# Start-up of the first FFN reordered: constants and expert weights split over finer semaphores, token groups interleaved with the first hidden tiles

A Trainium2 kernel in raw Bass, reviewed for correctness before it was run.

## The reference

~~~python
import numpy as np
import jax
import jax.numpy as jnp
def _softmax(x, axis=-1):
    return jax.nn.softmax(x, axis=axis)
def _gelu(x):
    return jax.nn.gelu(x, approximate=True)
def _silu(x):
    return jax.nn.silu(x)
def _sigmoid(x):
    return jax.nn.sigmoid(x)
def _layernorm(x, axis=-1, eps=1e-05):
    m = jnp.mean(x, axis=axis, keepdims=True)
    v = jnp.var(x, axis=axis, keepdims=True)
    return (x - m) / jnp.sqrt(v + eps)
def _scatter_add(tgt, idx, src, axis=0):
    return tgt.at[idx].add(src)
def _segment_sum(src, seg, n):
    return jax.ops.segment_sum(src, seg, n)
kernel_name = 'mk_macaron_d1_jaxref_r8_023bc1'
def setup_inputs(seed: int=0):
    np.random.seed(seed)
    _w = jnp.asarray
    def _L0_attn_setup():
        import jax, jax.numpy as jnp
        import numpy as np
        KEY_DIM = 16
        key = jax.random.key(seed)
        k1, k2, k3, k4, k5 = jax.random.split(key, 5)
        B, N, D, H, KD, VD = (2, 256, 128, 16, 16, 64)
        return {'x': jax.random.normal(k1, (B, N, D), dtype=jnp.float32), 'query_proj': jax.random.normal(k2, (H, KD, D), dtype=jnp.float32) * 0.02, 'key_proj': jax.random.normal(k3, (H, KD, D), dtype=jnp.float32) * 0.02, 'value_proj': jax.random.normal(k4, (H, VD, D), dtype=jnp.float32) * 0.02, 'output_proj': jax.random.normal(k5, (D, H, VD), dtype=jnp.float32) * 0.02}
    _L0_attn_in = _L0_attn_setup()
    def _L0_ffn_setup():
        import jax, jax.numpy as jnp
        import numpy as np
        NS, L, H = (8, 256, 128)
        M, E, K = (512, 8, 2)
        EPS = 1e-09
        key = jax.random.key(seed)
        ks = jax.random.split(key, 5)
        s = 0.02
        return {'x': jax.random.normal(ks[0], (NS, L, H), jnp.float32), 'Wr': jax.random.normal(ks[1], (H, E), jnp.float32) * s, 'br': jnp.zeros((E,), jnp.float32), 'W1': jax.random.normal(ks[2], (E, H, M), jnp.float32) * s, 'b1': jnp.zeros((E, M), jnp.float32), 'W2': jax.random.normal(ks[3], (E, M, H), jnp.float32) * s, 'b2': jnp.zeros((E, H), jnp.float32)}
    _L0_ffn_in = _L0_ffn_setup()
    _d = {'L0_attn_x': _L0_attn_in['x'], 'L0_attn_query_proj': _L0_attn_in['query_proj'], 'L0_attn_key_proj': _L0_attn_in['key_proj'], 'L0_attn_value_proj': _L0_attn_in['value_proj'], 'L0_attn_output_proj': _L0_attn_in['output_proj'], 'L0_ffn_Wr': _L0_ffn_in['Wr'], 'L0_ffn_br': _L0_ffn_in['br'], 'L0_ffn_W1': _L0_ffn_in['W1'], 'L0_ffn_b1': _L0_ffn_in['b1'], 'L0_ffn_W2': _L0_ffn_in['W2'], 'L0_ffn_b2': _L0_ffn_in['b2']}
    _x0 = _d['L0_attn_x']
    _d['L0_attn_x'] = jax.random.normal(jax.random.fold_in(jax.random.key(seed), 1), (2, 1024, 128), dtype=_x0.dtype)
    del _x0
    return _d
def reference(L0_attn_x, L0_attn_query_proj, L0_attn_key_proj, L0_attn_value_proj, L0_attn_output_proj, L0_ffn_Wr, L0_ffn_br, L0_ffn_W1, L0_ffn_b1, L0_ffn_W2, L0_ffn_b2):
    def _L0_attn_ref(x, query_proj, key_proj, value_proj, output_proj):
        import jax, jax.numpy as jnp
        import numpy as np
        KEY_DIM = 16
        q = jnp.einsum('bnd,hkd->bnhk', x, query_proj)
        k = jnp.einsum('bnd,hkd->bnhk', x, key_proj)
        v = jnp.einsum('bnd,hvd->bnhv', x, value_proj)
        sim = jnp.einsum('bnkh,bmhk->bnhm', q, k)
        scale = jnp.asarray(1.0 / np.sqrt(KEY_DIM), dtype=sim.dtype)
        attn = jax.nn.softmax(sim * scale, axis=1)
        o = jnp.einsum('bnhm,bmhv->bnhv', attn, v)
        return jnp.einsum('bnhv,dhv->bnd', o, output_proj)
    def _L0_ffn_ref(x, Wr, br, W1, b1, W2, b2):
        import jax, jax.numpy as jnp
        import numpy as np
        NS, L, H = (8, 256, 128)
        M, E, K = (512, 8, 2)
        EPS = 1e-09
        ns, seq, h = x.shape
        flat = x.reshape(-1, h)
        logits = flat @ Wr + br
        probs = jax.nn.softmax(logits, axis=-1)
        vals, idx = jax.lax.top_k(probs, K)
        w = vals / (jnp.sum(vals, axis=-1, keepdims=True) + EPS)
        out_acc = jnp.zeros_like(flat)
        weight_acc = jnp.zeros((flat.shape[0],), flat.dtype)
        for e in range(E):
            we = jnp.sum(w * (idx == e), axis=-1)
            hmid = jax.nn.gelu(flat @ W1[e] + b1[e], approximate=False)
            y = hmid @ W2[e] + b2[e]
            out_acc = out_acc + we[:, None] * y
            weight_acc = weight_acc + we
        out = out_acc / (weight_acc[:, None] + EPS)
        return out.reshape(ns, seq, h)
    x = L0_attn_x
    x = x + 0.5 * _L0_ffn_ref(_layernorm(x, axis=-1), L0_ffn_Wr, L0_ffn_br, L0_ffn_W1, L0_ffn_b1, L0_ffn_W2, L0_ffn_b2)
    x = x + _L0_attn_ref(_layernorm(x, axis=-1), L0_attn_query_proj, L0_attn_key_proj, L0_attn_value_proj, L0_attn_output_proj)
    x = x + 0.5 * _L0_ffn_ref(_layernorm(x, axis=-1), L0_ffn_Wr, L0_ffn_br, L0_ffn_W1, L0_ffn_b1, L0_ffn_W2, L0_ffn_b2)
    return x
_drawn_inputs = setup_inputs
def setup_inputs(seed=0):
    import zlib
    import numpy as np
    out = dict(_drawn_inputs(seed))
    spreads = {'L0_ffn_br': (0.0, 0.1), 'L0_ffn_b1': (0.0, 0.469), 'L0_ffn_b2': (0.0, 0.1)}
    factors = {'L0_attn_query_proj': 8.0,
     'L0_attn_key_proj': 8.0,
     'L0_attn_value_proj': 8.0,
     'L0_attn_output_proj': 8.0}
    for name, (base, spread) in spreads.items():
        noise = np.random.default_rng([zlib.crc32(name.encode()), seed]).standard_normal(out[name].shape)
        drawn = base * np.exp(spread * noise) if base else spread * noise
        out[name] = jnp.asarray(drawn.astype(out[name].dtype))
    for name, factor in factors.items():
        out[name] = (out[name] * factor).astype(out[name].dtype)
    return out
~~~

## The kernel before

This version passed the check below.

Parts that the change does not touch are left out, as marked.

~~~python
import concourse.bass as bass
from concourse import mybir
from contextlib import ExitStack
F32 = mybir.dt.float32
F32R = mybir.dt.float32r
ALU = mybir.AluOpType
ACT = mybir.ActivationFunctionType
AX = mybir.AxisListType
P = 128
D = 128
B, N = 2, 1024
TOK = B * N
NT = TOK // P
GR = TOK // 512
TPG = NT // GR
E, M = 8, 512
MC = M // P
H, KD, VD = 16, 16, 64
MT = N // P
NP = H // 2
PAIRS = B * NP
STEPS = PAIRS * MT
ERING, VRING, SLOTS = 8, 4, 3
LEAD = 5
WARM = 4
LN_EPS = 1e-5
EPS = 1e-9
SCALE = float(KD) ** -0.5
C_ID, C_PRI = 0, P
C_W = P + E
def macaron_kernel(nc, x, cst, wqk, wv, wo, wr, br, w1, b1, w2, b2, out):
    ctx = ExitStack()
    with ctx:
        def sem(name):
            return ctx.enter_context(nc.semaphore(name))
        def sb(name, shape, dt, stack=ctx):
            return stack.enter_context(nc.sbuf_tensor(name, shape, dt))
        ps = ctx.enter_context(nc.psum_tensor("ps", [P, 8 * 512], F32))
# ... lines 39 to 61 left out
        w2hi = sb("w2hi", [P, 2, MC * D], F32R)
        w2lo = sb("w2lo", [P, 2, MC * D], F32R)
        ffn = ExitStack()
        gb = sb("gb", [P, 2, TOK], F32, ffn)
# ... lines 66 to 83 left out
        V = sb("V", [P, NT, H * VD], F32, att)
# ... lines 85 to 102 left out
        raw = ExitStack()
        wqkraw = sb("wqkraw", [P, 4 * P], F32, raw)
        wvraw = sb("wvraw", [P, H * VD], F32, raw)
        raw.close()
        ef = sb("ef", [P, ERING, N], F32, att)
        att.close()
        qkd = nc.dram_tensor("qk_parts", [2, H, KD, 4, TOK], F32, kind="Internal").ap()
        gd = [nc.dram_tensor(f"gates{f}", [P, P], F32, kind="Internal").ap() for f in range(2)]
        x_v = x.rearrange("b n d -> (b n) d").rearrange("(g t p) d -> g p t d", g=GR, p=P)
        out_v = out.rearrange("b n d -> (b n) d").rearrange("(g t p) d -> g p t d", g=GR, p=P)
        s_x = [sem(f"s_x{g}") for g in range(GR)]
        s_cst = sem("s_cst")
        s_fill = sem("s_fill")
        s_warm = sem("s_warm")
        s_out = sem("s_out")
        class Norm:
            def __init__(self, k, src):
                self.k, self.src = k, src
                self.back = sem(f"n{k}_back")
                self.res = sem(f"n{k}_res")
                self.st = sem(f"n{k}_st")
                self.mv = sem(f"n{k}_mv")
                self.eps = sem(f"n{k}_eps")
                self.rstd = sem(f"n{k}_rstd")
                self.xn = sem(f"n{k}_xn")
                self.fwd = sem(f"n{k}_fwd")
                self.x32 = sem(f"n{k}_x32")
                self.hi = sem(f"n{k}_hi")
                self.lo = sem(f"n{k}_lo")
        norms = [Norm(0, None), Norm(1, acc), Norm(2, None), Norm(3, acc)]
        Y_BANKS = (4, 6, 7, 5)
        def back_bank(n, g):
            return 4 if n.k == 2 else (4, 6, 0, 1)[g]
        def forward_bank(n, g):
            return (4, 3, 3, 3)[g] if n.k == 1 else 6 + g % 2
        def back_pe(pe, n, g):
            F = ffns[n.k // 2]
            pe.wait_ge(F.acc, A0 + GR * (E - 2) + g + 1)
            for t in range(TPG):
                at = (g * TPG + t) * P
                last = nc.tensor.transpose(bank(back_bank(n, g))[:, t * P:(t + 1) * P], n.src[:, at:at + P], ident)
            last.then_inc(n.back, 1)
        def residual_dve(dve, n, g):
            dve.wait_ge(n.back, g - 1 if n.k == 2 else g + 1)
            xg = xt[:, g * TPG:(g + 1) * TPG, :]
            nc.vector.tensor_tensor(xg, xg, bank(back_bank(n, g)).rearrange("p (t d) -> p t d", d=D),
                                    ALU.add).then_inc(n.res, 1)
        def forward_pe(pe, n, g):
            pe.wait_ge(n.xn, g + 1)
            if g >= 2:
                pe.wait_ge(n.lo, g if n.k == 1 else g - 1)
            elif n.k == 1:
                pe.wait_ge(n.res, g + 1)
            for t in range(TPG):
                last = nc.tensor.transpose(bank(forward_bank(n, g))[:, t * P:(t + 1) * P], xn[:, g % 2, t, :], ident)
            last.then_inc(n.fwd, 1)
        def high_act(act, n, g):
            cols = slice(g * 512, (g + 1) * 512)
            act.wait_ge(n.fwd, g + 1)
            if n.k != 1:
                nc.scalar.activation(xf[:, cols], bank(forward_bank(n, g)), ACT.Copy).then_inc(n.x32, 1)
            nc.scalar.activation(xhi[:, cols], bank(forward_bank(n, g)), ACT.Copy).then_inc(n.hi, 1)
        def rstd_pool(pool, n, g):
            r = rstd[:, g * TPG:(g + 1) * TPG]
            pool.wait_ge(n.mv, g + 1)
            nc.gpsimd.tensor_scalar(r, mv[:, g * TPG:(g + 1) * TPG, 1], LN_EPS, None, ALU.add).then_inc(n.eps, 1)
            pool.wait_ge(n.eps, g + 1)
            nc.gpsimd.tensor_tensor(r, r, mhalf[:, :], ALU.pow).then_inc(n.rstd, 1)
        def statistics_dve(dve, n, g):
            if n.k == 0:
                dve.wait_ge(s_x[g], 16)
            elif n.k == 2 and g < 2:
                dve.wait_ge(s_res, TPG * (g + 1))
            else:
                dve.wait_ge(n.res, g - 1 if n.k == 2 else g + 1)
            for t in range(g * TPG, (g + 1) * TPG):
                last = nc.vector.bn_stats(stats[:, t, :], xt[:, t, :])
# ... lines 180 to 183 left out
            last.then_inc(n.mv, 1)
        def scaled_dve(dve, n, g):
            dve.wait_ge(n.rstd, g + 1)
            if g >= 2:
                dve.wait_ge(n.fwd, g - 1)
            for t in range(TPG):
                a = g * TPG + t
                last = nc.vector.tensor_scalar(xn[:, g % 2, t, :], xt[:, a, :], mv[:, a, 0:1], rstd[:, a:a + 1],
                                               ALU.subtract, ALU.mult)
            last.then_inc(n.xn, 1)
        def low_dve(dve, n, g):
            cols = slice(g * 512, (g + 1) * 512)
            dve.wait_ge(n.hi, g + 1)
            nc.vector.tensor_tensor(xlo[:, cols], bank(forward_bank(n, g)), xhi[:, cols].bitcast(F32),
                                    ALU.subtract).then_inc(n.lo, 1)
        class Ffn:
            def __init__(self, f, n, after):
# ... lines 201 to 208 left out
                self.gTs = sem(f"f{f}_gTs")
                self.gd = sem(f"f{f}_gd")
                self.whi = sem(f"f{f}_whi")
                self.wready = sem(f"f{f}_wready")
                self.h = sem(f"f{f}_h")
                self.gelu = sem(f"f{f}_gelu")
                self.hi = sem(f"f{f}_hi")
                self.lo = sem(f"f{f}_lo")
                self.y = sem(f"f{f}_y")
                self.scaled = sem(f"f{f}_scaled")
                self.gated = sem(f"f{f}_gated")
                self.acc = sem(f"f{f}_acc")
                self.w = [sem(f"f{f}_w{u}") for u in range(2)]
                self.gb = [sem(f"f{f}_gb{u}") for u in range(2)]
                self.b1 = [sem(f"f{f}_b1{u}") for u in range(2)]
        ffns = [Ffn(0, norms[0], norms[1]), Ffn(1, norms[2], norms[3])]
        Y0 = A0 = 2
        S0 = L0 = 4
        SKEW = 3
        ACT_HI = 2
        def load_expert(q, F, e, u):
            q.dma_start(w1raw[:, u, :], w1[bass.ds(e, 1), :, :].rearrange("a p n -> (a p) n")).then_inc(F.w[u], 16)
            q.dma_start(w2raw[:, u, :], w2[bass.ds(e, 1), :, :].rearrange("a p n -> (a p) n")).then_inc(F.w[u], 16)
        def load_gates(q, F, e, u):
            src = gd[F.f].rearrange("a b -> (a b)").rearrange("(e n) -> e n", e=E)[bass.ds(e, 1), :]
            q.dma_start(gb[:, u, :], src.broadcast_to([P, TOK])).then_inc(F.gb[u], 16)
        def load_bias(q, F, e, u):
            q.dma_start(b1_sb[:, u, :], b1[bass.ds(e, 1), :, :].rearrange("a p n -> (a p) n")).then_inc(F.b1[u], 16)
        def first_weights_sync(sp, F):
            for e in range(2):
                load_expert(sp, F, e, e)
                load_bias(sp, F, e, e)
        def first_weights_act(act, F):
            act.wait_ge(F.w[0], 32)
            high_weights(F, 0)
        def first_weights_pool(pool, F):
            pool.wait_ge(F.whi, 1)
            low_weights(F, 0)
        def high_weights(F, u):
            nc.scalar.activation(w1hi[:, u, :], w1raw[:, u, :], ACT.Copy)
            nc.scalar.activation(w2hi[:, u, :], w2raw[:, u, :], ACT.Copy).then_inc(F.whi, 1)
        def low_weights(F, u):
            nc.gpsimd.tensor_tensor(w1lo[:, u, :], w1raw[:, u, :], w1hi[:, u, :].bitcast(F32), ALU.subtract)
            nc.gpsimd.tensor_tensor(w2lo[:, u, :], w2raw[:, u, :], w2hi[:, u, :].bitcast(F32),
                                    ALU.subtract).then_inc(F.wready, 1)
        def ffn_sync(sp, F):
            sp.wait_ge(F.gTs, 1)
            sp.dma_start(gd[F.f], gT[:, :]).then_inc(F.gd, 16)
            sp.wait_ge(F.gd, 16)
            for e in range(2):
                load_gates(sp, F, e, e)
            def refill(i):
                for u in range(2):
                    sp.wait_ge(F.wready, i * 2 + (u + 1))
                    load_expert(sp, F, i * 2 + (u + 2), u)
                for u in range(2):
                    sp.wait_ge(F.gelu, i * 32 + 16 * (u + 1))
                    load_bias(sp, F, i * 2 + (u + 2), u)
                    if isinstance(i, int):
                        sp.wait_ge(F.gated, (GR + 1, 2 * GR)[u])
                    else:
                        sp.wait_ge(F.scaled, i * 8 + (S0 + 4 * (u + 1)))
                    load_gates(sp, F, i * 2 + (u + 2), u)
# ... lines 272 to 279 left out
        def next_expert(i, s):
            return s % GR == 0 and not (isinstance(i, int) and i == E // 2 - 1 and s >= GR)
        def logits_pe(pe, F, g):
            pe.wait_ge(F.n.x32, g + 1)
            for t in range(g * TPG, (g + 1) * TPG):
                last = nc.tensor.matmul(bank(5)[:, t * E:(t + 1) * E], xf[:, t * P:(t + 1) * P], wr_sb[:, :],
                                        start=True, stop=True)
            last.then_inc(F.logit, 1)
        def ffn_pe(pe, F, outproj):
            n = F.n
            def hidden(i, s):
                u, tt = (s // GR) % 2, s % GR
                if tt == 0:
                    pe.wait_ge(F.wready, i * 2 + (s // GR + 1))
                if isinstance(i, int) and i == 0 and s < GR:
                    pe.wait_ge(n.lo, tt + 1)
                for mc in range(MC):
                    if not (isinstance(i, int) and i == 0 and s == 0):
                        pe.wait_ge(F.lo, i * 32 + (4 * s + mc - 3 + L0))
                    w = slice(mc * P, (mc + 1) * P)
                    cols = slice(tt * 512, (tt + 1) * 512)
                    nc.tensor.matmul(bank(mc), w1lo[:, u, w], xhi[:, cols], start=True, stop=False)
                    nc.tensor.matmul(bank(mc), w1hi[:, u, w], xlo[:, cols], start=False, stop=False)
                    nc.tensor.matmul(bank(mc), w1hi[:, u, w], xhi[:, cols], start=False, stop=True).then_inc(F.h, 1)
            def output(i, s):
                u = s // GR
                pe.wait_ge(F.scaled, i * 8 + (s + S0 - 3))
                y = bank(Y_BANKS[s % 4])
                for mc in range(MC):
                    pe.wait_ge(F.lo, i * 32 + (4 * s + mc + 1 + L0))
                    w = slice(mc * D, (mc + 1) * D)
                    nc.tensor.matmul(y, w2lo[:, u, w], hhi[:, s % 2, mc, :], start=(mc == 0), stop=False)
                    nc.tensor.matmul(y, w2hi[:, u, w], hlo[:, s % 2, mc, :], start=False, stop=False)
                    last = nc.tensor.matmul(y, w2hi[:, u, w], hhi[:, s % 2, mc, :], start=False, stop=(mc == MC - 1))
                last.then_inc(F.y, 1)
            def first():
                forward_pe(pe, n, 0)
                forward_pe(pe, n, 1)
                if outproj:
                    outproj(2)
                logits_pe(pe, F, 0)
                logits_pe(pe, F, 1)
                hidden(0, 0)
                if outproj:
                    pe.wait_ge(n.res, 1)
                    outproj(3)
                forward_pe(pe, n, 2)
                hidden(0, 1)
                if outproj:
                    pe.wait_ge(n.res, 2)
                output(0, 0)
                forward_pe(pe, n, 3)
                logits_pe(pe, F, 2)
                hidden(0, 2)
                logits_pe(pe, F, 3)
                output(0, 1)
                hidden(0, 3)
                output(0, 2)
                hidden(0, 4)
                pe.wait_ge(F.g, 1)
                nc.tensor.transpose(bank(5)[:, P:2 * P], gte[:, :, :].rearrange("p e t -> p (e t)"),
                                    ident).then_inc(F.gT, 1)
                pe.wait_ge(F.gTs, 1)
                output(0, 3)
                for s in range(4, 2 * GR):
                    hidden(0, s + 1)
                    output(0, s)
            def body(i):
                for s in range(2 * GR):
                    hidden(i, s + 1)
                    output(i, s)
            def last(i):
                for s in range(2 * GR - 1):
                    hidden(i, s + 1)
                    if s >= 2 * GR - 3:
                        back_pe(pe, F.after, s - 2 * GR + 3)
# ... lines 356 to 358 left out
        def ffn_act(act, F):
            n = F.n
            def front(i, s):
                u = s // GR % 2
                if s % GR == 0:
                    act.wait_ge(F.b1[u], i * 16 + (s // (2 * GR) + 1) * 16)
                for mc in range(MC):
                    act.wait_ge(F.h, i * 32 + (4 * s + mc + 1))
                    if mc == ACT_HI:
                        act.wait_ge(F.y, i * 8 + (s + Y0 - 1))
                    if mc >= ACT_HI:
                        nc.scalar.activation(hhi[:, s % 2, mc, :], bank(mc), ACT.Gelu, bias=b1_sb[:, u, mc:mc + 1])
                    nc.scalar.activation(bank(mc), bank(mc), ACT.Gelu,
                                         bias=b1_sb[:, u, mc:mc + 1]).then_inc(F.gelu, 1)
            def back(i, s):
                if s % GR == 0:
                    u = (s // GR + 1) % 2
                    act.wait_ge(F.y, i * 8 + (s + Y0))
                    act.wait_ge(F.w[u], (i + (s // GR + 1) // 2) * 32 + 32)
                    high_weights(F, u)
            def first():
                high_act(act, n, 0)
                high_act(act, n, 1)
                front(0, 0)
                high_act(act, n, 2)
                front(0, 1)
                back(0, 0)
                high_act(act, n, 3)
                front(0, 2)
                act.wait_ge(F.sh, 1)
                nc.scalar.activation(ex[:, :, :], pr[:, :, :], ACT.Exp).then_inc(F.ex, 1)
                for s in range(2, 2 * GR):
                    front(0, s + 1)
                    back(0, s)
                    if s == 5 and F.f == 0:
                        att_weights_act(act)
            def body(i):
                for s in range(2 * GR):
                    front(i, s + 1)
                    back(i, s)
            def last(i):
                for s in range(2 * GR - 1):
                    front(i, s + 1)
                    if s == 0:
                        back(i, s)
            ffn_units(act, first, body, last)
        def ffn_pool(pool, F):
            def add(i, s):
                tt = s % GR
                pool.wait_ge(F.scaled, i * 8 + (s + 1 + S0))
                a = acc[:, tt * 512:(tt + 1) * 512]
                nc.gpsimd.tensor_tensor(a, a, ysc[:, s % 2, :], ALU.add).then_inc(F.acc, 1)
            def weights(i, s):
                if s % GR == GR - 2:
                    pool.wait_ge(F.whi, i * 2 + (s // GR + 3))
                    low_weights(F, s // GR)
            def gate_first(tt):
                if tt == 0:
                    pool.wait_ge(F.gb[0], 16)
                pool.wait_ge(F.scaled, S0 + tt + 1)
                a = acc[:, tt * 512:(tt + 1) * 512]
                nc.gpsimd.tensor_tensor(a, a, gb[:, 0, tt * 512:(tt + 1) * 512], ALU.mult).then_inc(F.gated, 1)
            def gate_second(s):
                tt = s % GR
                if tt == 0:
                    pool.wait_ge(F.gb[1], 16)
                pool.wait_ge(F.scaled, S0 + s + 1)
                y = ysc[:, s % 2, :]
                nc.gpsimd.tensor_tensor(y, y, gb[:, 1, tt * 512:(tt + 1) * 512], ALU.mult).then_inc(F.gated, 1)
            def first():
                pool.wait_ge(F.whi, 2)
                low_weights(F, 1)
                weights(0, 2)
                gate_first(0)
# ... lines 433 to 460 left out
        def ffn_dve(dve, F):
            n = F.n
            def router():
# ... lines 464 to 479 left out
                linked()
                nc.vector.tensor_tensor(pr[:, :, :], pr[:, :, :], over(col[:, 0, :]), ALU.subtract).then_inc(F.sh, 1)
                yield
                dve.wait_ge(F.sh, 1)
# ... lines 484 to 529 left out
            def chunks(i, s, part, gates=iter(()), links=0):
                for mc in part:
                    dve.wait_ge(F.gelu, i * 32 + (4 * s + mc + 1))
                    if mc < ACT_HI:
                        nc.vector.tensor_copy(hhi[:, s % 2, mc, :], bank(mc)).then_inc(F.hi, 1)
                        for _ in range(links):
                            next(gates, None)
                        dve.wait_ge(F.hi, i * 8 * ACT_HI + (ACT_HI * s + mc + 1))
                    nc.vector.tensor_tensor(hlo[:, s % 2, mc, :], bank(mc), hhi[:, s % 2, mc, :].bitcast(F32),
                                            ALU.subtract).then_inc(F.lo, 1)
                    for _ in range(links):
                        next(gates, None)
            def front(i, s, gates=iter(()), links=0):
                dve.wait_ge(F.y, i * 8 + (s + Y0 - 1))
                chunks(i, s, range(MC), gates, links)
            def back(i, s):
                u, tt = s // GR, s % GR
                dve.wait_ge(F.y, i * 8 + (s + 1 + Y0))
                if isinstance(i, int) and i == 0:
                    into = acc[:, tt * 512:(tt + 1) * 512] if s < GR else ysc[:, s % 2, :]
                    if s >= GR + 2:
                        dve.wait_ge(F.acc, s + A0 - 1 - GR)
                    nc.vector.tensor_scalar(into, bank(Y_BANKS[s % 4]), b2_sb[:, u:u + 1], None,
                                            ALU.add).then_inc(F.scaled, 1)
                    return
                if tt == 0:
                    dve.wait_ge(F.gb[u], i * 16 + 16)
                dve.wait_ge(F.acc, i * 8 + (s + A0 - 1 - GR))
                nc.vector.scalar_tensor_tensor(ysc[:, s % 2, :], bank(Y_BANKS[s % 4]), b2_sb[:, bass.ds(i * 2 + u, 1)],
                                               gb[:, u, tt * 512:(tt + 1) * 512], ALU.add,
                                               ALU.mult).then_inc(F.scaled, 1)
            def first():
                if n.k == 0:
                    statistics_dve(dve, n, 0)
                    statistics_dve(dve, n, 1)
                    scaled_dve(dve, n, 0)
                    statistics_dve(dve, n, 2)
                    scaled_dve(dve, n, 1)
                    low_dve(dve, n, 0)
                    statistics_dve(dve, n, 3)
                    low_dve(dve, n, 1)
                    scaled_dve(dve, n, 2)
                    scaled_dve(dve, n, 3)
                    dve.wait_ge(s_cst, 64)
                    front(0, 0)
                    low_dve(dve, n, 2)
                else:
                    scaled_dve(dve, n, 0)
                    scaled_dve(dve, n, 1)
                    low_dve(dve, n, 0)
                    low_dve(dve, n, 1)
                    residual_dve(dve, n, 2)
                    statistics_dve(dve, n, 2)
                    front(0, 0)
                    scaled_dve(dve, n, 2)
                    residual_dve(dve, n, 3)
                    statistics_dve(dve, n, 3)
                    low_dve(dve, n, 2)
                    scaled_dve(dve, n, 3)
                front(0, 1)
                low_dve(dve, n, 3)
                gates = router()
                for _ in range(3):
                    next(gates)
                front(0, 2, gates, 2)
                front(0, 3, gates, 2)
                for _ in gates:
                    pass
                back(0, 0)
                back(0, 1)
                dve.wait_ge(F.gT, 1)
                nc.vector.tensor_copy(gT[:, :], bank(5)[:, P:2 * P]).then_inc(F.gTs, 1)
                front(0, 4)
                for s in range(2, 2 * GR):
                    front(0, s + SKEW)
                    back(0, s)
            def body(i):
                for s in range(2 * GR):
                    front(i, s + SKEW)
                    back(i, s)
            def last(i):
                m = F.after
                front(i, 3)
                back(i, 0)
                front(i, 4)
                back(i, 1)
                front(i, 5)
                back(i, 2)
                back(i, 3)
                back(i, 4)
                front(i, 6)
                residual_dve(dve, m, 0)
                back(i, 5)
                if m.k == 1:
                    statistics_dve(dve, m, 0)
                dve.wait_ge(F.y, i * 8 + (6 + Y0))
                chunks(i, 7, (0, 1))
                if m.k == 1:
                    scaled_dve(dve, m, 0)
                chunks(i, 7, (2, 3))
                back(i, 6)
                if m.k == 1:
                    residual_dve(dve, m, 1)
                    back(i, 7)
                    low_dve(dve, m, 0)
                    statistics_dve(dve, m, 1)
                else:
                    residual_dve(dve, m, 1)
                    back(i, 7)
                    residual_dve(dve, m, 2)
                    residual_dve(dve, m, 3)
# ... lines 641 to 663 left out
        VA, VALL = 16, 2 * NT
        UNITS = [(what, hg, g) for g in range(GR) for what in range(2) for hg in range(2)]
        PAIR_DMAS = 2
        ST = 4 * 16
        HEADS = 2 * STEPS
# ... lines 669 to 683 left out
        def att_weights_act(act):
            act.wait_ge(s_wqk, 16)
            nc.scalar.activation(wqkhi[:, :], wqkraw[:, :], ACT.Copy).then_inc(s_whi, 1)
            act.wait_ge(s_wv, 16)
            nc.scalar.activation(wvhi[:, :], wvraw[:, :], ACT.Copy).then_inc(s_whi, 1)
        def att_weights_pool(pool):
            pool.wait_ge(s_whi, 1)
            nc.gpsimd.tensor_tensor(wqklo[:, :], wqkraw[:, :], wqkhi[:, :].bitcast(F32), ALU.subtract).then_inc(s_wlo, 1)
            pool.wait_ge(s_whi, 2)
            nc.gpsimd.tensor_tensor(wvlo[:, :], wvraw[:, :], wvhi[:, :].bitcast(F32), ALU.subtract).then_inc(s_wlo, 1)
        def att_sync(sp):
            def load_pair(k):
# ... lines 696 to 726 left out
        def att_pe(pe):
# ... lines 728 to 731 left out
            def queries(u):
                what, hg, g = UNITS[u]
                pe.wait_ge(n.lo, g + 1)
                if u == 1:
                    pe.wait_ge(ffns[0].scaled, S0 + GR * E)
                if u >= 2:
                    pe.wait_ge(s_qklo, u - 1)
# ... lines 739 to 742 left out
                nc.tensor.matmul(o, wqkhi[:, w], xlo[:, cols], start=False, stop=False)
                nc.tensor.matmul(o, wqkhi[:, w], xhi[:, cols], start=False, stop=True).then_inc(s_qk, 1)
            def values(unit):
                t, half = divmod(unit, 2)
                if unit == 0:
                    pe.wait_ge(ffns[0].scaled, S0 + GR * E)
                if unit == 2:
                    pe.wait_ge(n.res, 2)
# ... lines 751 to 764 left out
                nc.tensor.matmul(o, xhi[:, cols], wvlo[:, w], start=False, stop=False)
                nc.tensor.matmul(o, xhi[:, cols], wvhi[:, w], start=False, stop=True).then_inc(s_v, 1)
            def scores(heads):
                heads = [u for u in heads if u < HEADS]
# ... lines 769 to 781 left out
            def products(t, half):
# ... lines 783 to 793 left out
                last.then_inc(s_av[half], 1)
            def outproj(b, j, o):
                for p in range(NP):
                    last = nc.tensor.matmul(o, oT[b][:, p, j * P:(j + 1) * P], wo_sb[:, p, :],
# ... lines 798 to 828 left out
            for t in range(STEPS):
# ... lines 830 to 832 left out
                if m == 0 and k >= NP:
                    pe.wait_ge(s_o[0], k)
                    pe.wait_ge(s_o[1], k)
                    outproj(0, k - NP, bank(7)[:, 0:D]).then_inc(s_op, 1)
                products(t, 1)
            pe.wait_ge(s_o[0], PAIRS)
            pe.wait_ge(s_o[1], PAIRS)
            def outproj_group(g):
                for tt in range(TPG):
                    last = outproj(1, (g - 2) * TPG + tt, bank(back_bank(norms[2], g))[:, tt * D:(tt + 1) * D])
                last.then_inc(norms[2].back, 1)
            return outproj_group
        def att_act(act):
            nc.scalar.activation(warm[:, 1:2], mhalf[:, 0:1], ACT.Exp)
            high_act(act, norms[1], 0)
            def values(unit):
                act.wait_ge(s_v, unit + 1)
                nc.scalar.activation(value_tile(unit), bank(value_bank(unit)), ACT.Copy).then_inc(s_va, 1)
            def high_part(n):
                act.wait_ge(s_qk, n + 1)
# ... lines 853 to 874 left out
            def second_half(k):
# ... lines 876 to 879 left out
                act.wait_ge(s_av[1], last_step(k) + 1)
                nc.scalar.activation(oT[b][:, p, 512:1024], bank(7), ACT.Copy).then_inc(s_o[1], 1)
            for u in range(HEADS):
                if u == 2 * first_step(NP + 4):
# ... lines 884 to 892 left out
        def att_dve(dve):
            n = norms[1]
            def low_part(u):
                dve.wait_ge(s_qkhi, u + 1)
                nc.vector.scalar_tensor_tensor(stlo[:, u % 4, :], bank(4 + u % 2), (SCALE, 1.0)[UNITS[u][0]],
                                               sthi[:, u % 4, :].bitcast(F32), ALU.mult,
                                               ALU.subtract).then_inc(s_qklo, 1)
            def values(unit):
                dve.wait_ge(s_v, unit + 1)
# ... lines 902 to 947 left out
            for u in range(HEADS):
                maxima(u)
                if u < 2:
                    values(29 + 2 * u)
                if u % 2 == 1 and u >= 3:
                    inverses((u - 3) // 2)
                for k in range(PAIRS - 1):
                    if u == 2 * last_step(k) + 5:
                        first_half(k)
                    if k >= NP - 1 and u == 2 * first_step(k + 1) + 6:
                        residual(k - NP + 1)
            statistics_dve(dve, norms[2], 0)
            inverses(STEPS - 1)
            statistics_dve(dve, norms[2], 1)
            first_half(PAIRS - 1)
        def att_pool(pool):
            for t in range(STEPS):
                if t == first_step(NP + 4):
                    first_weights_pool(pool, ffns[1])
                k, m = divmod(t, MT)
                b, p = divmod(k, NP)
                r = 2 * (t % VRING)
                pool.wait_ge(s_rs, t + 1)
                if t >= VRING:
                    pool.wait_ge(s_av[1], t - VRING + 1)
                nc.gpsimd.tensor_tensor(vs[:, t % VRING, :].rearrange("q (h v) -> q h v", h=2),
                                        V[:, b * MT + m, p * 2 * VD:(p + 1) * 2 * VD].rearrange("q (h v) -> q h v", h=2),
                                        rsum[:, r:r + 2].unsqueeze(2).broadcast_to([P, 2, VD]),
                                        ALU.mult).then_inc(s_vs, 1)
        block = ctx.enter_context(nc.Block())
        @block.sync
        def _(sp):
            def load_x(g):
                sp.dma_start(xt[:, g * TPG:(g + 1) * TPG, :], x_v[g]).then_inc(s_x[g], 16)
            load_x(0)
            sp.dma_start(consts[:, :], cst).then_inc(s_cst, 16)
            load_x(1)
            load_expert(sp, ffns[0], 0, 0)
            load_x(2)
            load_x(3)
            sp.dma_start(wr_sb[:, :], wr).then_inc(s_cst, 16)
            sp.dma_start(br_sb[:, :], br.unsqueeze(0).broadcast_to([P, E])).then_inc(s_cst, 16)
            sp.dma_start(b2_sb[:, :], b2).then_inc(s_cst, 16)
            load_bias(sp, ffns[0], 0, 0)
            load_expert(sp, ffns[0], 1, 1)
            load_bias(sp, ffns[0], 1, 1)
            att_weights_sync(sp)
            ffn_sync(sp, ffns[0])
            att_sync(sp)
            ffn_sync(sp, ffns[1])
            for g in range(GR):
                sp.wait_ge(norms[3].res, g + 1)
                sp.dma_start(out_v[g], xt[:, g * TPG:(g + 1) * TPG, :]).then_inc(s_out, 16)
            sp.wait_ge(s_out, 16 * GR)
            for F in ffns:
                sp.wait_ge(F.gd, 16)
        @block.gpsimd
        def _(pool):
            nc.gpsimd.memset(mhalf[:, :], -0.5).then_inc(s_fill, 1)
            pool.wait_ge(s_fill, 1)
            for g in range(3):
                rstd_pool(pool, norms[0], g)
            first_weights_pool(pool, ffns[0])
            rstd_pool(pool, norms[0], 3)
            ffn_pool(pool, ffns[0])
            for g in range(1, GR):
                rstd_pool(pool, norms[1], g)
            att_pool(pool)
            for g in range(GR):
                rstd_pool(pool, norms[2], g)
            ffn_pool(pool, ffns[1])
        @block.scalar
        def _(act):
            act.wait_ge(s_fill, 1)
            nc.scalar.activation(warm[:, 0:1], mhalf[:, 0:1], ACT.Gelu)
            first_weights_act(act, ffns[0])
            ffn_act(act, ffns[0])
            att_act(act)
            ffn_act(act, ffns[1])
        @block.vector
        def _(dve):
            nc.vector.memset(acc[:, 0:512], 0.0).then_inc(s_warm, 1)
            for F in ffns:
                marks_dve(dve, F)
            ffn_dve(dve, ffns[0])
            att_dve(dve)
            ffn_dve(dve, ffns[1])
        @block.tensor
        def _(pe):
            pe.wait_ge(s_warm, 1)
            for _ in range(WARM):
                nc.tensor.matmul(bank(7), acc[:, 0:P], acc[:, 0:512], start=True, stop=True)
            pe.wait_ge(s_cst, 64)
            ffn_pe(pe, ffns[0], None)
            outproj_group = att_pe(pe)
            ffn_pe(pe, ffns[1], outproj_group)
            for g in (2, 3):
                back_pe(pe, norms[3], g)
def kernel(L0_attn_x, L0_attn_query_proj, L0_attn_key_proj, L0_attn_value_proj, L0_attn_output_proj,
           L0_ffn_Wr, L0_ffn_br, L0_ffn_W1, L0_ffn_b1, L0_ffn_W2, L0_ffn_b2):
    import numpy as np
    import concourse.bacc as bacc
    from concourse.bass_utils import run_bass_kernel_spmd
    query = np.asarray(L0_attn_query_proj).reshape(KD, H, D).transpose(1, 0, 2)
    key = np.asarray(L0_attn_key_proj)
    consts = np.zeros((P, C_W), np.float32)
    consts[:, C_ID:C_ID + P] = np.eye(P)
    consts[:, C_PRI:] = E - np.arange(E)
    arrays = {
        "x": L0_attn_x,
        "cst": consts,
        "wqk": np.concatenate([query.reshape(H * KD, D), key.reshape(H * KD, D)]).T,
        "wv": np.asarray(L0_attn_value_proj).reshape(H * VD, D).T,
        "wo": np.asarray(L0_attn_output_proj).transpose(1, 2, 0),
        "wr": L0_ffn_Wr,
        "br": L0_ffn_br,
        "w1": L0_ffn_W1,
        "b1": np.asarray(L0_ffn_b1).reshape(E, MC, P).transpose(0, 2, 1),
        "w2": np.asarray(L0_ffn_W2).reshape(E, MC, P, D).transpose(0, 2, 1, 3).reshape(E, P, MC * D),
        "b2": np.asarray(L0_ffn_b2).T,
    }
    nc = bacc.Bacc("TRN2", target_bir_lowering=False, num_devices=1)
    feed, args = {}, []
    for name, a in arrays.items():
        a = np.ascontiguousarray(a)
        feed[f"in_{name}"] = a
        args.append(nc.dram_tensor(f"in_{name}", a.shape, F32, kind="ExternalInput").ap())
    args.append(nc.dram_tensor("out_0", (B, N, D), F32, kind="ExternalOutput").ap())
# ... lines 1076 to 1078 left out
~~~

## The change

The change shortens the time before the first expert matmul. The identity and the two weight layers of expert 0 get semaphores of their own. PE can then transpose token group 0 and run `hidden(0, 0)` as soon as `w1lo` and `xlo` exist, without waiting for the router constants. ACT, DVE and Pool are reordered too: each of statistics, scaling, high part, low part and hidden tile comes for group 0 before it comes for the other groups, though DVE takes the statistics of group 1 before the low part of group 0. The rounded copy `xhi` is now made before the plain copy `xf`, so the low part can start sooner.

~~~diff
--- before.py
+++ after.py
@@ -111,8 +111,9 @@
         x_v = x.rearrange("b n d -> (b n) d").rearrange("(g t p) d -> g p t d", g=GR, p=P)
         out_v = out.rearrange("b n d -> (b n) d").rearrange("(g t p) d -> g p t d", g=GR, p=P)
         s_x = [sem(f"s_x{g}") for g in range(GR)]
         s_cst = sem("s_cst")
+        s_id = sem("s_id")
         s_fill = sem("s_fill")
         s_warm = sem("s_warm")
         s_out = sem("s_out")
         class Norm:
@@ -159,10 +160,12 @@
         def high_act(act, n, g):
             cols = slice(g * 512, (g + 1) * 512)
             act.wait_ge(n.fwd, g + 1)
             if n.k != 1:
+                nc.scalar.activation(xhi[:, cols], bank(forward_bank(n, g)), ACT.Copy).then_inc(n.hi, 1)
                 nc.scalar.activation(xf[:, cols], bank(forward_bank(n, g)), ACT.Copy).then_inc(n.x32, 1)
-            nc.scalar.activation(xhi[:, cols], bank(forward_bank(n, g)), ACT.Copy).then_inc(n.hi, 1)
+            else:
+                nc.scalar.activation(xhi[:, cols], bank(forward_bank(n, g)), ACT.Copy).then_inc(n.hi, 1)
         def rstd_pool(pool, n, g):
             r = rstd[:, g * TPG:(g + 1) * TPG]
             pool.wait_ge(n.mv, g + 1)
             nc.gpsimd.tensor_scalar(r, mv[:, g * TPG:(g + 1) * TPG, 1], LN_EPS, None, ALU.add).then_inc(n.eps, 1)
@@ -217,19 +220,26 @@
                 self.y = sem(f"f{f}_y")
                 self.scaled = sem(f"f{f}_scaled")
                 self.gated = sem(f"f{f}_gated")
                 self.acc = sem(f"f{f}_acc")
-                self.w = [sem(f"f{f}_w{u}") for u in range(2)]
+                self.w1 = [sem(f"f{f}_w1{u}") for u in range(2)]
+                self.w2 = [sem(f"f{f}_w2{u}") for u in range(2)]
+                self.w1hi = sem(f"f{f}_w1hi")
+                self.w1lo = sem(f"f{f}_w1lo")
                 self.gb = [sem(f"f{f}_gb{u}") for u in range(2)]
                 self.b1 = [sem(f"f{f}_b1{u}") for u in range(2)]
         ffns = [Ffn(0, norms[0], norms[1]), Ffn(1, norms[2], norms[3])]
         Y0 = A0 = 2
         S0 = L0 = 4
         SKEW = 3
         ACT_HI = 2
+        def load_first_layer(q, F, e, u):
+            q.dma_start(w1raw[:, u, :], w1[bass.ds(e, 1), :, :].rearrange("a p n -> (a p) n")).then_inc(F.w1[u], 16)
+        def load_second_layer(q, F, e, u):
+            q.dma_start(w2raw[:, u, :], w2[bass.ds(e, 1), :, :].rearrange("a p n -> (a p) n")).then_inc(F.w2[u], 16)
         def load_expert(q, F, e, u):
-            q.dma_start(w1raw[:, u, :], w1[bass.ds(e, 1), :, :].rearrange("a p n -> (a p) n")).then_inc(F.w[u], 16)
-            q.dma_start(w2raw[:, u, :], w2[bass.ds(e, 1), :, :].rearrange("a p n -> (a p) n")).then_inc(F.w[u], 16)
+            load_first_layer(q, F, e, u)
+            load_second_layer(q, F, e, u)
         def load_gates(q, F, e, u):
             src = gd[F.f].rearrange("a b -> (a b)").rearrange("(e n) -> e n", e=E)[bass.ds(e, 1), :]
             q.dma_start(gb[:, u, :], src.broadcast_to([P, TOK])).then_inc(F.gb[u], 16)
         def load_bias(q, F, e, u):
@@ -238,13 +248,21 @@
             for e in range(2):
                 load_expert(sp, F, e, e)
                 load_bias(sp, F, e, e)
         def first_weights_act(act, F):
-            act.wait_ge(F.w[0], 32)
-            high_weights(F, 0)
+            act.wait_ge(F.w1[0], 16)
+            nc.scalar.activation(w1hi[:, 0, :], w1raw[:, 0, :], ACT.Copy).then_inc(F.w1hi, 1)
+            act.wait_ge(F.w2[0], 16)
+            nc.scalar.activation(w2hi[:, 0, :], w2raw[:, 0, :], ACT.Copy).then_inc(F.whi, 1)
         def first_weights_pool(pool, F):
+            pool.wait_ge(F.w1hi, 1)
+            nc.gpsimd.tensor_tensor(w1lo[:, 0, :], w1raw[:, 0, :], w1hi[:, 0, :].bitcast(F32),
+                                    ALU.subtract).then_inc(F.w1lo, 1)
+            if F.f == 0:
+                rstd_pool(pool, norms[0], 1)
             pool.wait_ge(F.whi, 1)
-            low_weights(F, 0)
+            nc.gpsimd.tensor_tensor(w2lo[:, 0, :], w2raw[:, 0, :], w2hi[:, 0, :].bitcast(F32),
+                                    ALU.subtract).then_inc(F.wready, 1)
         def high_weights(F, u):
             nc.scalar.activation(w1hi[:, u, :], w1raw[:, u, :], ACT.Copy)
             nc.scalar.activation(w2hi[:, u, :], w2raw[:, u, :], ACT.Copy).then_inc(F.whi, 1)
         def low_weights(F, u):
@@ -288,9 +306,11 @@
         def ffn_pe(pe, F, outproj):
             n = F.n
             def hidden(i, s):
                 u, tt = (s // GR) % 2, s % GR
-                if tt == 0:
+                if isinstance(i, int) and i == 0 and s == 0:
+                    pe.wait_ge(F.w1lo, 1)
+                elif tt == 0:
                     pe.wait_ge(F.wready, i * 2 + (s // GR + 1))
                 if isinstance(i, int) and i == 0 and s < GR:
                     pe.wait_ge(n.lo, tt + 1)
                 for mc in range(MC):
@@ -302,8 +322,10 @@
                     nc.tensor.matmul(bank(mc), w1hi[:, u, w], xlo[:, cols], start=False, stop=False)
                     nc.tensor.matmul(bank(mc), w1hi[:, u, w], xhi[:, cols], start=False, stop=True).then_inc(F.h, 1)
             def output(i, s):
                 u = s // GR
+                if isinstance(i, int) and i == 0 and s == 0:
+                    pe.wait_ge(F.wready, 1)
                 pe.wait_ge(F.scaled, i * 8 + (s + S0 - 3))
                 y = bank(Y_BANKS[s % 4])
                 for mc in range(MC):
                     pe.wait_ge(F.lo, i * 32 + (4 * s + mc + 1 + L0))
@@ -312,22 +334,29 @@
                     nc.tensor.matmul(y, w2hi[:, u, w], hlo[:, s % 2, mc, :], start=False, stop=False)
                     last = nc.tensor.matmul(y, w2hi[:, u, w], hhi[:, s % 2, mc, :], start=False, stop=(mc == MC - 1))
                 last.then_inc(F.y, 1)
             def first():
-                forward_pe(pe, n, 0)
-                forward_pe(pe, n, 1)
                 if outproj:
+                    forward_pe(pe, n, 0)
+                    forward_pe(pe, n, 1)
                     outproj(2)
-                logits_pe(pe, F, 0)
-                logits_pe(pe, F, 1)
-                hidden(0, 0)
-                if outproj:
+                    logits_pe(pe, F, 0)
+                    logits_pe(pe, F, 1)
+                    hidden(0, 0)
                     pe.wait_ge(n.res, 1)
                     outproj(3)
-                forward_pe(pe, n, 2)
-                hidden(0, 1)
-                if outproj:
+                    forward_pe(pe, n, 2)
+                    hidden(0, 1)
                     pe.wait_ge(n.res, 2)
+                else:
+                    forward_pe(pe, n, 0)
+                    hidden(0, 0)
+                    forward_pe(pe, n, 1)
+                    pe.wait_ge(s_cst, 48)
+                    logits_pe(pe, F, 0)
+                    hidden(0, 1)
+                    forward_pe(pe, n, 2)
+                    logits_pe(pe, F, 1)
                 output(0, 0)
                 forward_pe(pe, n, 3)
                 logits_pe(pe, F, 2)
                 hidden(0, 2)
@@ -373,17 +402,25 @@
             def back(i, s):
                 if s % GR == 0:
                     u = (s // GR + 1) % 2
                     act.wait_ge(F.y, i * 8 + (s + Y0))
-                    act.wait_ge(F.w[u], (i + (s // GR + 1) // 2) * 32 + 32)
+                    act.wait_ge(F.w1[u], (i + (s // GR + 1) // 2) * 16 + 16)
+                    act.wait_ge(F.w2[u], (i + (s // GR + 1) // 2) * 16 + 16)
                     high_weights(F, u)
             def first():
                 high_act(act, n, 0)
-                high_act(act, n, 1)
-                front(0, 0)
-                high_act(act, n, 2)
-                front(0, 1)
-                back(0, 0)
+                if n.k == 0:
+                    front(0, 0)
+                    high_act(act, n, 1)
+                    front(0, 1)
+                    high_act(act, n, 2)
+                    back(0, 0)
+                else:
+                    high_act(act, n, 1)
+                    front(0, 0)
+                    high_act(act, n, 2)
+                    front(0, 1)
+                    back(0, 0)
                 high_act(act, n, 3)
                 front(0, 2)
                 act.wait_ge(F.sh, 1)
                 nc.scalar.activation(ex[:, :, :], pr[:, :, :], ACT.Exp).then_inc(F.ex, 1)
@@ -560,20 +597,21 @@
                                                ALU.mult).then_inc(F.scaled, 1)
             def first():
                 if n.k == 0:
                     statistics_dve(dve, n, 0)
+                    scaled_dve(dve, n, 0)
                     statistics_dve(dve, n, 1)
-                    scaled_dve(dve, n, 0)
+                    low_dve(dve, n, 0)
+                    scaled_dve(dve, n, 1)
                     statistics_dve(dve, n, 2)
-                    scaled_dve(dve, n, 1)
-                    low_dve(dve, n, 0)
-                    statistics_dve(dve, n, 3)
+                    front(0, 0)
                     low_dve(dve, n, 1)
                     scaled_dve(dve, n, 2)
+                    statistics_dve(dve, n, 3)
+                    front(0, 1)
+                    low_dve(dve, n, 2)
                     scaled_dve(dve, n, 3)
-                    dve.wait_ge(s_cst, 64)
-                    front(0, 0)
-                    low_dve(dve, n, 2)
+                    dve.wait_ge(s_cst, 48)
                 else:
                     scaled_dve(dve, n, 0)
                     scaled_dve(dve, n, 1)
                     low_dve(dve, n, 0)
@@ -585,9 +623,9 @@
                     residual_dve(dve, n, 3)
                     statistics_dve(dve, n, 3)
                     low_dve(dve, n, 2)
                     scaled_dve(dve, n, 3)
-                front(0, 1)
+                    front(0, 1)
                 low_dve(dve, n, 3)
                 gates = router()
                 for _ in range(3):
                     next(gates)
@@ -979,17 +1017,18 @@
         def _(sp):
             def load_x(g):
                 sp.dma_start(xt[:, g * TPG:(g + 1) * TPG, :], x_v[g]).then_inc(s_x[g], 16)
             load_x(0)
-            sp.dma_start(consts[:, :], cst).then_inc(s_cst, 16)
+            sp.dma_start(consts[:, :], cst).then_inc(s_id, 16)
+            load_first_layer(sp, ffns[0], 0, 0)
             load_x(1)
-            load_expert(sp, ffns[0], 0, 0)
+            load_bias(sp, ffns[0], 0, 0)
+            load_second_layer(sp, ffns[0], 0, 0)
             load_x(2)
             load_x(3)
             sp.dma_start(wr_sb[:, :], wr).then_inc(s_cst, 16)
             sp.dma_start(br_sb[:, :], br.unsqueeze(0).broadcast_to([P, E])).then_inc(s_cst, 16)
             sp.dma_start(b2_sb[:, :], b2).then_inc(s_cst, 16)
-            load_bias(sp, ffns[0], 0, 0)
             load_expert(sp, ffns[0], 1, 1)
             load_bias(sp, ffns[0], 1, 1)
             att_weights_sync(sp)
             ffn_sync(sp, ffns[0])
@@ -1004,11 +1043,11 @@
         @block.gpsimd
         def _(pool):
             nc.gpsimd.memset(mhalf[:, :], -0.5).then_inc(s_fill, 1)
             pool.wait_ge(s_fill, 1)
-            for g in range(3):
-                rstd_pool(pool, norms[0], g)
+            rstd_pool(pool, norms[0], 0)
             first_weights_pool(pool, ffns[0])
+            rstd_pool(pool, norms[0], 2)
             rstd_pool(pool, norms[0], 3)
             ffn_pool(pool, ffns[0])
             for g in range(1, GR):
                 rstd_pool(pool, norms[1], g)
@@ -1036,9 +1075,9 @@
         def _(pe):
             pe.wait_ge(s_warm, 1)
             for _ in range(WARM):
                 nc.tensor.matmul(bank(7), acc[:, 0:P], acc[:, 0:512], start=True, stop=True)
-            pe.wait_ge(s_cst, 64)
+            pe.wait_ge(s_id, 16)
             ffn_pe(pe, ffns[0], None)
             outproj_group = att_pe(pe)
             ffn_pe(pe, ffns[1], outproj_group)
             for g in (2, 3):
~~~

## The check

The check is the build for the chip, then a run in the instruction-level simulator with its race detector on. The run must end, and the outputs must be finite and agree with the reference within bounds. The ways it can end:

A. it passes
B. a data race: two accesses to the same memory (SBUF, PSUM or DRAM) that nothing orders, a PSUM bank conflict among them
C. a semaphore race: a wait that different increments can meet, or an increment or clear that is not ordered with a wait and can change what the wait sees
D. deadlock or hang: instructions wait on each other for ever, whether the build finds the cycle, the simulator stops, or the run times out
E. NaN or inf turns up in an output or on the way
F. wrong values: finite, but they differ from the reference by more than the check allows
G. a read of memory that was never written or still holds another tile's data, or an access out of bounds
H. the build refuses the kernel: no space, an operand or instruction that the hardware rules do not allow, or a check of the builder such as low-precision accumulation
I. the chip stops the program with an error

## The review, before the run

**Weight semaphores.** `F.w1[u]` and `F.w2[u]` each gain 16 per load. ACT waits for 16 on the first load. At `s == GR` it waits for `(i + 1) * 16 + 16`, which is 32 for `i = 0`, the count after the refill. Refills still wait on `F.wready`, which is raised on the `w2lo` op after `w1lo` in Pool order. Safe.

**Hidden without the second layer.** `hidden(0, 0)` reads only `w1hi`, `w1lo`, `xhi` and `xlo`, and it waits for `F.w1lo` and `n.lo`. `output(0, 0)` waits for `F.wready, 1` before using `w2lo`. `hidden(0, 4)` still waits for `wready` 2. Safe.

**Constants.** PE waits for `s_id, 16` before the transposes, and for `s_cst, 48` (wr, br, b2) before the logits. DVE waits for 48 before the router and `b2_sb`. The priorities in `consts` reach DVE through `s_id` → PE `n.fwd` → ACT `n.hi` → `low_dve`. Safe.

**Deadlock, FFN 0.**
- Group 0: stats 0 → `rstd` 1 → `xn` 1 → `fwd` 1 → `hi` 1 → `lo` 1 → `h` 1..4 → `gelu` 1..4 → `F.lo` 5..8.
- Group 1: Pool does `rstd_pool` 1 after `w1lo`. It needs only `mv` 2, which DVE raises before `low_dve(0)`. PE then does `forward_pe(1)`, ACT `high_act(1)`, DVE `low_dve(1)`, PE `hidden(0, 1)`.
- Group 2: `scaled_dve(2)` needs `rstd` 3 and `fwd` 1.
- Group 3: `forward_pe(3)` needs `xn` 4 and `lo` 2. DVE reaches `scaled_dve(3)` after `hi` 3, which needs only `fwd` 3.

No cycle. FFN 1 keeps its old order of calls in `first()`.

**PSUM overwrite by PE.** `n.lo` no longer implies that `xf` has been copied, so bank reuse needs `x32`.
- `forward_pe(2)` rewrites bank 6 after `logits_pe(0)` has waited for `x32` 1.
- `forward_pe(3)` rewrites bank 7 after `logits_pe(1)` has waited for `x32` 2.
- `output(0, 1)` and `output(0, 2)` follow `logits_pe(2)` and `logits_pe(3)`, and `hidden(0, 2)` and `hidden(0, 3)` have waited for `lo` 3 and 4.

FFN 1 also issues the logits first. Safe.

**ACT and DVE on one bank: least trusted.** `high_act` used to copy `xf` first and raise `n.hi` on the last read of the bank. `low_dve` waits for `n.hi`, so ACT had finished with the bank. Now the order is:
- `xhi <- bank`, `.then_inc(n.hi, 1)`
- `xf <- bank`, `.then_inc(n.x32, 1)`

`low_dve` waits only for `n.hi, g + 1`, then reads `bank(forward_bank(n, g))`. ACT meanwhile starts its 512-column `xf` read of the same bank on all 128 partitions. Nothing on DVE waits for `n.x32`; only PE does, in `logits_pe`. The pair is therefore unordered for every group of norms 0 and 2: bank 6 for groups 0 and 2, bank 7 for groups 1 and 3. It first arises at `low_dve(0)` against `xf` of group 0.

Both accesses are reads, so no bytes are corrupted in an ordinary memory model. The Trainium skill's page "PSUM — Partial Sum Buffer" nevertheless counts a ScalarE read beside a VectorE read of one bank and quadrant as a collision. The visible code before the change hands a bank from ACT to DVE only after ACT's last access, as `F.gelu` and `s_qkhi` do. The verdict depends on whether the race detector applies the bank rule to two reads. No line in the code restores the order.

**Numerics and shapes.** `xf`, `xhi` and `xlo` get the same values as before, and no access pattern changes. Nine semaphores are added; the visible total is below the 256 on the core, of which some are reserved.

A 0.34, B 0.57, C 0.02, D 0.02, E 0.005, F 0.015, G 0.01, H 0.015, I 0.005

Forecast: B

## The result

The version failed with a data race.

~~~text
PsumBankConflict: PSUM bank conflict (core 0): DVE READ(ps) and the earlier Activation READ(ps) both use PSUM bank 6, partitions 0-31, and nothing orders them: the earlier instruction is Activation instruction #5 and engine DVE is only synchronized with Activation instructions through #4. Two engines may not access one 2048-byte PSUM bank within the same 32-partition quadrant at the same time, reads included and whether or not their bytes overlap (here partitions 0-127 on Activation and 0-127 on DVE): the bank is one single-ported RAM per partition and the hardware does not arbitrate. On trn2 the NEFF runs to completion and NRT reports TRAINIUM_NC_ERROR_TYPE_PSUM_COLLISION (NRT_EXEC_COMPLETED_WITH_ERR, code 1004), a colliding read can return corrupted data and a colliding Activation or DVE write is mostly dropped; measured for every pairing of a PE write, an Activation read or write and a DVE read or write in one block, clean across quadrants and across banks. Order the two with a semaphore wait, or put them on different banks. (neuron-cc's scheduler fences such pairs, in a pass concourse does not run; Tile serializes the accesses to each PSUM bank.)
Prior Instruction I-1060 : ACT Activation out=[dt.float32@xf_set:[[2048, 128], [1, 512]]] in=[dt.float32@ps_set+3072:[[4096, 128], [1, 512]], 0, 1, 0] func=ActivationFunctionType.Copy  update:S[n0_x32]++1
Current Instruction I-2577 : DVE TensorTensor wait:S[n0_hi]>=1 out=[dt.float32r@xlo_set:[[2048, 128], [1, 512]]] in=[dt.float32@ps_set+3072:[[4096, 128], [1, 512]], dt.float32@xhi_set:[[2048, 128], [1, 512]]] op=AluOpType.subtract  update:S[n0_lo]++1
~~~

## The repair

A later version passed the same check. Against the failing version:

~~~diff
--- before.py
+++ after.py
@@ -151,26 +151,28 @@
         def forward_pe(pe, n, g):
             pe.wait_ge(n.xn, g + 1)
             if g >= 2:
                 pe.wait_ge(n.lo, g if n.k == 1 else g - 1)
             elif n.k == 1:
                 pe.wait_ge(n.res, g + 1)
             for t in range(TPG):
                 last = nc.tensor.transpose(bank(forward_bank(n, g))[:, t * P:(t + 1) * P], xn[:, g % 2, t, :], ident)
             last.then_inc(n.fwd, 1)
+        def full_act(act, n, g):
+            nc.scalar.activation(xf[:, g * 512:(g + 1) * 512], bank(forward_bank(n, g)), ACT.Copy).then_inc(n.x32, 1)
         def high_act(act, n, g):
-            cols = slice(g * 512, (g + 1) * 512)
             act.wait_ge(n.fwd, g + 1)
-            if n.k != 1:
-                nc.scalar.activation(xhi[:, cols], bank(forward_bank(n, g)), ACT.Copy).then_inc(n.hi, 1)
-                nc.scalar.activation(xf[:, cols], bank(forward_bank(n, g)), ACT.Copy).then_inc(n.x32, 1)
-            else:
-                nc.scalar.activation(xhi[:, cols], bank(forward_bank(n, g)), ACT.Copy).then_inc(n.hi, 1)
+            if n.k == 2 or (n.k == 0 and g >= 2):
+                full_act(act, n, g)
+            nc.scalar.activation(xhi[:, g * 512:(g + 1) * 512], bank(forward_bank(n, g)), ACT.Copy).then_inc(n.hi, 1)
+        def late_full_act(act, n, g):
+            act.wait_ge(n.lo, g + 1)
+            full_act(act, n, g)
         def rstd_pool(pool, n, g):
             r = rstd[:, g * TPG:(g + 1) * TPG]
             pool.wait_ge(n.mv, g + 1)
             nc.gpsimd.tensor_scalar(r, mv[:, g * TPG:(g + 1) * TPG, 1], LN_EPS, None, ALU.add).then_inc(n.eps, 1)
             pool.wait_ge(n.eps, g + 1)
             nc.gpsimd.tensor_tensor(r, r, mhalf[:, :], ALU.pow).then_inc(n.rstd, 1)
         def statistics_dve(dve, n, g):
             if n.k == 0:
                 dve.wait_ge(s_x[g], 16)
@@ -405,19 +407,21 @@
                     act.wait_ge(F.y, i * 8 + (s + Y0))
                     act.wait_ge(F.w1[u], (i + (s // GR + 1) // 2) * 16 + 16)
                     act.wait_ge(F.w2[u], (i + (s // GR + 1) // 2) * 16 + 16)
                     high_weights(F, u)
             def first():
                 high_act(act, n, 0)
                 if n.k == 0:
                     front(0, 0)
                     high_act(act, n, 1)
+                    late_full_act(act, n, 0)
                     front(0, 1)
+                    late_full_act(act, n, 1)
                     high_act(act, n, 2)
                     back(0, 0)
                 else:
                     high_act(act, n, 1)
                     front(0, 0)
                     high_act(act, n, 2)
                     front(0, 1)
                     back(0, 0)
                 high_act(act, n, 3)
~~~

## Which parts matter

Each of these was run through the same check:

- only the part of the repair at lines 160 to 167 (from `def high_act(act, n, g):`) of the failing version: deadlocked ("DeadlockException: Deadlock detected! / simulate(): machine quiescent with 34 timeline(s) still parked — deadlock: /   core 0 I-1075: parked on SemWait { wait: SyncWait { sync_type: semaphore, id: 164, ant_name: Some("f0_h"), wait_mode: sem_ge_imm, wait_value: Some(5), wait_reg: None }, receive_overhead_ns: 8 }")

## Why

**The fault.** For every norm but norm 1, the change swapped two ACT copies in `high_act`. The failing version runs

`nc.scalar.activation(xhi[:, cols], bank(forward_bank(n, g)), ACT.Copy).then_inc(n.hi, 1)`
`nc.scalar.activation(xf[:, cols], bank(forward_bank(n, g)), ACT.Copy).then_inc(n.x32, 1)`

Both read the same PSUM bank. In the version before, the `n.hi` copy came second, so its increment also meant that ACT had finished with the bank. After the swap `n.hi` is raised with one ACT read of that bank still to come.

DVE relies on `n.hi` alone. `low_dve` has `dve.wait_ge(n.hi, g + 1)` and then subtracts from `bank(forward_bank(n, g))`. In the printed code only PE waits for `n.x32`, in `logits_pe`.

**The message in numbers.**
- The wait `S[n0_hi]>=1` is `g + 1` with `g = 0`, so this is `low_dve(dve, n, 0)` of norm 0.
- `forward_bank` gives 6 + 0 % 2 = 6, and the input offset 3072 divided by 512 is bank 6.
- The activations on ACT up to that point are, in order: the Gelu into `warm`, the `w1hi` copy, the `w2hi` copy, the `xhi` copy and the `xf` copy. Counted from one, `xhi` is #4 and `xf` is #5. That fits "only synchronized with Activation instructions through #4", and the prior instruction does write `xf` and raise `n0_x32`.

The same order of copies serves groups 1 to 3 of norm 0 and all of norm 2. The message names one pair, that of group 0 of norm 0.

**The repair.** It orders the two readers in one of two ways.
- For norm 2, and for groups 2 and 3 of norm 0, `full_act` stands before the `xhi` copy again. `n.hi` is then raised after ACT's last read.
- For groups 0 and 1 of norm 0, `high_act` makes only `xhi`. The `xf` copy moves to `late_full_act`, whose `act.wait_ge(n.lo, g + 1)` holds ACT until DVE has read the bank.

Norm 1 has no `xf` copy in either version. Both ways are real semaphore orders, so the fault is cured and not hidden. Splitting out `full_act` is only a helper.

**Why both hunks are needed.** The hunk at `high_act` alone deadlocked. It removes the `xf` copies of groups 0 and 1 and nothing calls `late_full_act`, so `n.x32` is first raised in `high_act(act, n, 2)`.
- On ACT, in code order: `front(0, 0)`, `high_act(act, n, 1)`, `front(0, 1)`, then `high_act(act, n, 2)`.
- On PE, in code order: `hidden(0, 0)`, `forward_pe(pe, n, 1)`, `logits_pe(pe, F, 0)`, then `hidden(0, 1)`.

ACT stops at `front(0, 1)`, which waits for `F.h` of 4·1 + 0 + 1 = 5. `hidden(0, 1)` would give it, but stands behind `logits_pe(pe, F, 0)`. That waits for `n.x32` of 1, which stands behind `front(0, 1)` on ACT. The parked wait on `f0_h` with value 5 is this one.

The two calls in `first()` break the cycle. `late_full_act(act, n, 0)` stands before `front(0, 1)` on ACT, so `n.x32` reaches 1 in time. `late_full_act(act, n, 1)` serves `logits_pe(pe, F, 1)`.

**Not settled.** Putting `xf` before `xhi` again for all groups would also order the pair, and is smaller (not run on this version). It would lose the early `n.hi`. No run separates norm 2 from norm 0, and none shows whether the two reads overlap in time.

## On a chip

On a chip the fault could spoil a run whenever the two reads overlap. The Trainium skill's page "PSUM — Partial Sum Buffer" reports that a ScalarE read beside a VectorE read of one bank and quadrant raises the collision error (status 1004) and mostly returns wrong data, which could spoil both `xf` and `xlo`. Whether the overlap occurs on a given execution depends on when DVE reaches `low_dve`, which nothing shown measures.

## The review in hindsight

The review was right in letter, cause and place. The deciding step was to ask what `n.hi` still proves after the swap: "`low_dve` waits only for `n.hi, g + 1`, then reads `bank(forward_bank(n, g))`", joined with "Nothing on DVE waits for `n.x32`; only PE does". It also named the pair that the tool reported, `low_dve(0)` against `xf` of group 0 on bank 6.

Its check of PE's overwrites used `n.x32`, which kept the safe writer apart from the unsafe reader.

The hedge was larger than its evidence allowed. It left 0.34 on a pass, because it was not sure that the race detector applies the bank rule to two reads. The PSUM page it cited counts reads against reads and reports wrong data from them, and the check lists PSUM bank conflicts under races. It also named `s_qkhi` as a visible hand-over, although the line that raises that semaphore is among those left out.

## What to carry to other kernels

When two instructions that touch one PSUM bank change places, ask of each semaphore whether its increment still follows the engine's last access to that bank. On trn2 two reads by ScalarE and VectorE in one bank and quadrant need an order just as a write and a read do. When such a copy is moved later to restore the order, check every wait on its semaphore against the new place: here the moved definition without its calls left PE and ACT waiting on each other.
